# Multi-head cross-attention, then a product-key expert feed-forward layer with residuals

A Trainium2 kernel in raw Bass, and a series of changes to it. Each change is traced through the code, then its result is given.

The kernel runs attention in `SLOTS` slots and the expert layer over `TILES` (16) tiles of 128 tokens, with one program per engine ordered by semaphores. For each tile the vector engine's `search` takes the top 16 of each half of the product keys, the pool engine adds them into `NC` (50) candidates per head, and `choose` marks the best 16 of those. `make_keys` packs a place code with the weight bits into `wkey` and with the expert number into `ikey`, `extract` sorts both by code, and `decode` unpacks them for `tok`. Tiles below `NA` (5) are chosen beside attention with constants in SBUF; later tiles read copies of the constants in `psum[5]`. Counters such as `st1`, `cnd`, `cix` and `key` order the engines, and `Steps` counts an engine's own instructions.

## The inputs

The reference program's inputs, by name, type and shape:

~~~text
x: float32 [4, 512, 256]
ctx_1024: float32 [4, 512, 256]
L0_xattn_Wq: float32 [256, 256]
L0_xattn_bq: float32 [256]
L0_xattn_Wk: float32 [256, 256]
L0_xattn_bk: float32 [256]
L0_xattn_Wv: float32 [256, 256]
L0_xattn_bv: float32 [256]
L0_xattn_Wo: float32 [256, 256]
L0_xattn_bo: float32 [256]
L0_ffn_norm_w: float32 [256]
L0_ffn_wq: float32 [256, 2048]
L0_ffn_keys: float32 [8, 64, 2, 128]
L0_ffn_expert_down: float32 [4096, 256]
L0_ffn_expert_up: float32 [4096, 256]
~~~

## The kernel

This version passes the check below. Parts that the changes do not touch are left out, as marked.

~~~python
import numpy as np
import concourse.bass as bass
from concourse import mybir
from contextlib import ExitStack
F32 = mybir.dt.float32
BF16 = mybir.dt.bfloat16
I32 = mybir.dt.int32
U32 = mybir.dt.uint32
ALU = mybir.AluOpType
ACT = mybir.ActivationFunctionType
AX = mybir.AxisListType
B, S, D = 4, 512, 256
NT = B * S
P = 128
KD = D // P
H, DK = 16, 16
HG = 4
NG = B * H // HG
TB = S // P
NSLOT = 6
QPART = (0, 0, 1, 1, 0, 2)
KPART = (0, 1, 0, 1, 2, 0)
SK = NSLOT * DK
MR = 2
EPS = 1e-5
FH, NK, TOPK = 8, 64, 16
NE = NK * NK
HP = FH * 2
JL = NE // P
TILES = NT // P
CH = 2
TC = CH * P
TK = 16
BPT = P // TK
PAIR = 2
OJB = 4
TP = TK // PAIR
ROWS = [TOPK // (a + 1) for a in range(TOPK)]
NC = sum(ROWS)
SEGS = []
for _a, _n in enumerate(ROWS):
    if SEGS and SEGS[-1][2] == _n:
        SEGS[-1] = (SEGS[-1][0], SEGS[-1][1] + 1, _n, SEGS[-1][3])
    else:
        SEGS.append((_a, 1, _n, sum(ROWS[:_a])))
GONE = float(np.float32(-3.0e38))
PBITS, LOW = 25, 7
TWO_ONES = float(np.uint32(0x3F803F80).view(np.float32))
class Arena:
    def __init__(self, tensor, words):
        self.tensor, self.words, self.at = tensor, words, 0
    def take(self, words, dt=F32):
        a = self.at
        self.at += (words + 7) // 8 * 8
        assert self.at <= self.words, self.at
        v = self.tensor[:, a:a + words]
        return v if dt == F32 else v.bitcast(dt)
def build(nc, x, ctx_in, Wq, bq, Wk, bk, Wv, bv, Wo, bo, norm_w, wq, keys, down, up, out):
    ctx = ExitStack()
    with ctx:
        def sem(name):
            return ctx.enter_context(nc.semaphore(name))
        parts_d = nc.dram_tensor("parts_d", (B, 2, 3, D, S), BF16, kind="Internal").ap()
        mrow_d = nc.dram_tensor("mrow_d", (NG, MR * HG, S), BF16, kind="Internal").ap()
        x1_d = nc.dram_tensor("x1_d", (NT, D), F32, kind="Internal").ap()
        xn_d = nc.dram_tensor("xn_d", (P, KD, NT + P), F32, kind="Internal").ap()
        downT_d = nc.dram_tensor("downT_d", (P, KD, JL, P), F32, kind="Internal").ap()
        tok_d = nc.dram_tensor("tok_d", (TILES * P, 5 * P), BF16, kind="Internal").ap()
        WORDS = 53200
        mem = Arena(ctx.enter_context(nc.sbuf_tensor("mem", [P, WORDS], F32)), WORDS)
        psum = [ctx.enter_context(nc.psum_tensor(f"bank{i}", [P, 512], F32)) for i in range(8)]
        wqk = mem.take(KD * HP * NK).rearrange("p (k n) -> p k n", k=KD)
        identf = mem.take(P)
        identb = mem.take(P // 2, BF16)
        xs = mem.take(KD * P).rearrange("p (k t) -> p k t", k=KD)
        sim = mem.take(HP * NK)
        s16 = mem.take(HP * TOPK).rearrange("p (h c n) -> p h c n", h=FH, c=2)
        i16 = mem.take(HP * TOPK, I32).rearrange("p (h c n) -> p h c n", h=FH, c=2)
        iw = mem.take(HP * TOPK, I32).rearrange("p (h c n) -> p h c n", h=FH, c=2)
        one = mem.take(1)
        place_of = mem.take(2, I32)
        left = [mem.take(NK) for _ in range(2)]
        cand, c1, taken = (mem.take(FH * NC).rearrange("p (h n) -> p h n", h=FH) for _ in range(3))
        pair = mem.take(2 * FH * NC).rearrange("p (k h n) -> p k h n", k=2, h=FH)
        wkey, ikey = pair[:, 0], pair[:, 1]
        cidx = mem.take(FH * NC, I32).rearrange("p (h n) -> p h n", h=FH)
        pcode = mem.take(FH * NC, I32).rearrange("p (h n) -> p h n", h=FH)
        best = mem.take(FH * 16).rearrange("p (h n) -> p h n", h=FH)
        kA, kB = (mem.take(FH * TOPK).rearrange("p (h n) -> p h n", h=FH) for _ in range(2))
        wA, eH, eL = (mem.take(P, I32) for _ in range(3))
        wf = mem.take(P)
        wpos = mem.take(P)
        wres = mem.take(P)
        tok = mem.take(5 * P // 2, BF16).rearrange("p (c n) -> p c n", c=5)
        tokS = mem.take(5 * P // 2, BF16)
        iota = mem.take(P * PAIR // 2, BF16).rearrange("p (c t) -> p c t", c=P)
        mark = mem.at
# ... lines 98 to 138 left out
        rstd = [mem.take(TB) for _ in range(2)]
        half = mem.take(TB)
        half_exp = mem.take(1)
        st6e = mem.take(CH * 6).rearrange("p (t c) -> p t c", t=CH)
# ... lines 143 to 158 left out
        SLOTS = NG + 2
        NA = 5
        LAST = NA - 1
        TASKS = ([("search", h) for h in range(FH)] +  [("choose", s) for s in range(4)] +
                 [("keys", 0)] + [("extract", s) for s in range(4)])
        def spread(n_tiles, first, steps):
            n = n_tiles * len(TASKS)
            return [(first + t * (steps - first) // n, t // len(TASKS), *TASKS[t % len(TASKS)]) for t in range(n)]
        def choice_start(tile):
            return 2 * HG + 2 * tile
# ... lines 169 to 205 left out
        END = [(0, "oT", NG - 1), (0, "aT", (B - 1, 0)), (0, "aT", (B - 1, 1)), (0, "o", (B - 1, 0)), (0, "o", (B - 1, 1)),
               (4, "yT", (B - 1, 0)), (5, "yT", (B - 1, 1)), (6, "tok", LAST)]
        SIM_AT = (2, 4)
# ... lines 209 to 211 left out
        def place(name, index):
            e = order[(name, index)]
            return e % 2, e // 2, psum[6 + e % 2]
        def wait_taken(eng, name, index):
            bank, n, _ = place(name, index)
            eng.wait_ge(misc_read[bank], n + 1)
        def wait_filled(eng, name, index):
            bank, n, ps = place(name, index)
            eng.wait_ge(misc_full[bank], n + 1)
            return ps, misc_read[bank]
# ... lines 222 to 255 left out
        HBN = 8
# ... lines 257 to 293 left out
        def pool_splits(b, n):
            return n // 2 if b == 0 else 4 * b + n - 2
        def parts_ready(eng, b, n):
            if b == 0 and n % 2:
                eng.wait_ge(split_own, 4 * (n // 2 + 1))
            else:
                eng.wait_ge(split, 4 * (pool_splits(b, n) + 1))
        def sim_filled(eng, tile):
            if isinstance(tile, int) and tile < NA:
                if tile >= 0:
                    wait_filled(eng, "sim", (tile, 1))
            else:
                eng.wait_ge(sim_mm, tile * 2 - (2 * NA - 2))
        def sim_taken(eng, tile, n):
            if isinstance(tile, int) and tile < NA:
                wait_taken(eng, "sim", (tile, n))
            else:
                eng.wait_ge(sim_ev, tile * 2 - (2 * NA - 1 - n))
        def tok_filled(eng, tile):
            if isinstance(tile, int) and tile < NA:
                if tile >= 0:
                    wait_filled(eng, "tok", tile)
            else:
                eng.wait_ge(tok_mm, tile - (NA - 1))
        def block_weighed(eng, c):
            at_least(eng, ow_rdy, c + 1)
        def product_made(eng, k, q):
            if q % 2:
                eng.wait_ge(m_pool, k * 8 + (q // 2 + 1))
            else:
                eng.wait_ge(m_rdy, k * 8 + (q // 2 + 1))
        def at_least(eng, s, value):
            if isinstance(value, int) and value <= 0:
                return
            eng.wait_ge(s, value)
        class Steps:
            def __init__(self, eng, s):
                self.eng, self.s, self.n = eng, s, 0
            def count(self, instruction):
                instruction.then_inc(self.s, 1)
                self.n += 1
                return self.n
            def after(self, n):
                self.eng.wait_ge(self.s, n)
            def all(self):
                if self.n:
                    self.after(self.n)
            def restart(self):
                if self.n:
                    self.after(self.n)
                    self.eng.sem_clear(self.s)
                    self.n = 0
        def runs(eng, run):
            run(-1, 3, NA, 4, -1)
            run(2, 4, NA + 4, TILES - NA - 4, 2)
            run(6, 1, TILES, 0, 6)
            run(7, 1, TILES, 0, 7)
            run(8, 1, TILES, 0, 8)
        def on(k, lo, hi):
            return k is None or lo <= k <= hi
        FEW = 3
# ... lines 355 to 378 left out
        def back(k, par, kk, q, lag):
            q -= lag
            if q >= 0:
                return k, par, kk, q
            return k - 1, 1 - par, None if kk is None else kk - 1, q + 16
        def by_block(numbers):
            return numbers[:, 0:P], numbers[:, P:5 * P].rearrange("p (b c t) -> p b c t", b=BPT, c=4)
        def weighing(q, tt):
            own = oj[q // OJB % 2][:, q % OJB * TP:(q % OJB + 1) * TP]
            i0 = own.unsqueeze(1).to_broadcast([P, 3, TP, JL, PAIR])
            w = by_block(tt)[1][:, q % BPT, 1:4, :].rearrange("p w (a t) -> p w a t", a=TP)
            return i0, w.unsqueeze(3).to_broadcast([P, 3, TP, JL, PAIR])
        def stack(g, w, s):
            b, r = g // HG, g % HG
            tile, n, c = (qst, 0, QPART[s]) if w == "q" else (kst, 1, KPART[s])
            rows = parts_d[b, n, c, r * HG * DK:(r + 1) * HG * DK, :]
            return tile[g % 4][s * DK:(s + 1) * DK], rows.rearrange("(h d) t -> d h t", d=DK)
        block = ctx.enter_context(nc.Block())
        @block.sync
        def _(sp):
            def load_weight(n, src, done):
                sp.dma_start(w_sb[n], src.rearrange("(k p) n -> p k n", p=P)).then_inc(done, 16)
            def load_x(b):
                if b >= 3:
                    wait_taken(sp, "o", (b - 3, 1))
                sp.dma_start(x_sb[b % 3], x[b].rearrange("(t p) d -> p t d", p=P)).then_inc(x_ld[b % 3], 16)
                if b >= 2:
                    wait_taken(sp, "cT", (b - 2, 1))
                sp.dma_start(c_sb[b % 2], ctx_in[b].rearrange("(t p) d -> p t d", p=P)).then_inc(c_ld[b % 2], 16)
            def store_parts(b, n):
                parts_ready(sp, b, n)
                dst = parts_d[b, n % 2, :, (n // 2) * P:(n // 2 + 1) * P, :].rearrange("c p t -> p c t")
                sp.dma_start(dst, part[n % 2]).then_inc(part_wr[n], 16)
# ... lines 412 to 420 left out
            def relay_max(g):
                wait_taken(sp, "max", g)
                sp.dma_start(mrow_d[g], mrow[g % 2][0:MR * HG, :]).then_inc(mr_wr[g % 2], 16)
                sp.wait_ge(mr_wr[g % 2], 16 * (g // 2 + 1))
                sp.dma_start(qst[g % 4][SK:SK + MR], mrow_d[g].rearrange("(c h) t -> c h t", c=MR)).then_inc(mr_ld[g % 4], 16)
# ... lines 426 to 437 left out
            def store_sum(b, e):
                n = 2 * b + e
                rows = slice(b * S + e * TC, b * S + (e + 1) * TC)
                sp.wait_ge(e_out, 2 * (n + 1))
                sp.dma_start(x1_d[rows, :].rearrange("(t p) d -> p t d", p=P), x1[e]).then_inc(x1_wr[e], 16)
            def store_normed(b, e):
                n = 2 * b + e
                rows = slice(b * S + e * TC, b * S + (e + 1) * TC)
                wait_taken(sp, "yT", (b, e))
                sp.dma_start(xn_d[:, :, rows], xnT[e]).then_inc(xn_wr[e], 16)
                if n == HBN - 1:
                    sp.dma_start(xn_d[:, :, NT:NT + P], xnT[e][:, :, TC - P:TC]).then_inc(xn_wr[e], 16)
            def load_sim_input(tile):
                if not isinstance(tile, int) or tile > 0:
                    sim_filled(sp, tile - 1)
                sp.dma_start(xs, xn_d[:, :, bass.ds(tile * P, P)]).then_inc(xs_ld, 16)
            def store_choice(tile):
                if isinstance(tile, int) and tile < NA:
                    wait_taken(sp, "tok", tile)
                else:
                    sp.wait_ge(tok_ev, tile - (NA - 1))
                sp.dma_start(tok_d[bass.ds(tile * P, P), :], tokS).then_inc(tok_wr, 16)
            load_x(0)
# ... lines 461 to 469 left out
            load_weight(3, Wo, o_ld)
            sp.dma_start(bo_sb, bo.rearrange("(o n) -> o n", o=1).to_broadcast([P, D])).then_inc(o_ld, 16)
            for k in range(KD):
                sp.dma_start(bvT[:, k:k + 1], bv[k * P:(k + 1) * P].rearrange("(p o) -> p o", o=1)).then_inc(o_ld, 16)
# ... lines 474 to 480 left out
            for g in range(SLOTS):
# ... lines 482 to 509 left out
                if g < JL // 2:
                    wait_taken(sp, "down", g)
                    sp.dma_start(downT_d[:, :, 2 * g:2 * g + 2, :], dT[g % 2]).then_inc(dT_wr[g % 2], 16)
                if g == choice_start(tile) and 1 <= tile <= NA:
                    store_choice(tile - 1)
            def load_choice(tile, r):
                if isinstance(tile, int):
                    block_weighed(sp, (tile - 3) * BPT - 1)
                    block_weighed(sp, (tile - 3) * BPT - 2)
                    at_least(sp, oh_rdy, (tile - 3) * BPT)
                sp.wait_ge(tok_wr, (tile + 1) * 16)
                sp.dma_start(tokT[r], tok_d[bass.ds(tile * P, P), :]).then_inc(tokT_ld[r], 16)
            JQ = JL // 4
            def load_down(i):
                sp.dma_start(downT[:, :, i * JQ:(i + 1) * JQ, :], downT_d[:, :, i * JQ:(i + 1) * JQ, :]).then_inc(dt_ld[i], 16)
            def load_up(i):
                src = up.rearrange("(p j) d -> p j d", j=JL)[:, i * JQ:(i + 1) * JQ, :]
                sp.dma_start(up_sb[:, i * JQ:(i + 1) * JQ, :], src).then_inc(up_ld[i], 16)
# ... lines 528 to 531 left out
            load_choice(1, 1)
            load_sim_input(NA)
            load_down(0)
            load_down(1)
# ... lines 536 to 573 left out
                        load_choice(k * 2 + 3, 3 if par == 0 else 1)
                    if q == 15 and on(kk, -1, 5):
                        load_choice(k * 2 + 4, 0 if par == 0 else 2)
            runs(sp, run)
            sp.wait_ge(out_wr, 8 * 16)
        @block.gpsimd
        def _(pool):
            nc.gpsimd.memset(identf, 0.0).then_inc(consts, 1)
            nc.gpsimd.memset(ones, 1.0).then_inc(consts, 1)
            nc.gpsimd.memset(half, -0.5).then_inc(consts, 1)
            nc.gpsimd.memset(place_of[:, 0:1], NK << LOW).then_inc(econst, 1)
            nc.gpsimd.memset(place_of[:, 1:2], 1 << LOW).then_inc(econst, 1)
            nc.gpsimd.memset(one, 1.0).then_inc(econst, 1)
            nc.gpsimd.iota(pcode, pattern=[[0, FH], [1, NC]], base=8, channel_multiplier=0).then_inc(econst, 1)
            pool.wait_ge(consts, 3)
            nc.gpsimd.affine_select(out=identf, in_=identf, compare_op=ALU.not_equal, fill=1.0, base=0,
                                    pattern=[[-1, P]], channel_multiplier=1).then_inc(consts, 1)
            pool.wait_ge(consts, 4)
            nc.gpsimd.tensor_copy(identb, identf).then_inc(consts, 1)
            steps = Steps(pool, pool_step)
            def each_segment(o, first, second):
                heads = o.shape[1]
                for a, rows, n, at in SEGS:
                    i0 = first[:, :, a:a + rows].unsqueeze(3).to_broadcast([P, heads, rows, n])
                    i1 = second[:, :, 0:n].unsqueeze(2).to_broadcast([P, heads, rows, n])
                    to = o[:, :, at:at + rows * n].rearrange("p h (a b) -> p h a b", a=rows)
                    if rows == 1:
                        to, i0, i1 = to[:, :, 0, :], i0[:, :, 0, :], i1[:, :, 0, :]
                    yield to, i0, i1
            HH = FH // 2
            def candidates(u, half):
                heads = slice(half * HH, (half + 1) * HH)
                at_least(pool, st1, u * FH + (half + 1) * HH)
                if half == 0:
                    at_least(pool, key, u)
                for to, i0, i1 in each_segment(cand[:, heads], s16[:, heads, 0, :], s16[:, heads, 1, :]):
                    nc.gpsimd.tensor_tensor(to, i0, i1, ALU.add).then_inc(cnd, 1)
            def expert_numbers(u):
                if isinstance(u, int) and u == 0:
                    pool.wait_ge(pcd, 1)
                    pool.wait_ge(econst, 4)
                at_least(pool, key, u)
                steps.all()
                n0 = steps.count(nc.gpsimd.tensor_tensor(iw, i16, place_of.unsqueeze(1).unsqueeze(3)
                                                         .to_broadcast([P, FH, 2, TOPK]), ALU.mult))
                steps.after(n0)
                for to, i0, i1 in each_segment(cidx, iw[:, :, 0, :], iw[:, :, 1, :]):
                    nc.gpsimd.tensor_tensor(to, i0, i1, ALU.add).then_inc(cix, 1)
            def weight_parts(v):
                w, c = wpos, tok
                pool.wait_ge(dec_w, v + 1)
                tok_filled(pool, v - 1)
                steps.all()
                n = steps.count(nc.gpsimd.tensor_tensor(w, wf, one.to_broadcast([P, P]), ALU.mult))
                steps.after(n)
                n = steps.count(nc.gpsimd.tensor_scalar(w, w, 0.0, None, ALU.max))
                steps.after(n)
                n = steps.count(nc.gpsimd.tensor_copy(c[:, 2, :], w))
                steps.after(n)
                n = steps.count(nc.gpsimd.tensor_tensor(wres, w, c[:, 2, :], ALU.subtract))
                steps.after(n)
                n = steps.count(nc.gpsimd.tensor_copy(c[:, 3, :], wres))
                steps.after(n)
                nc.gpsimd.tensor_tensor(c[:, 4, :], wres, c[:, 3, :], ALU.subtract).then_inc(wsp, 1)
            def first_rstd(b):
                pool.wait_ge(ln_stat, 8 * (b + 1))
                nc.gpsimd.tensor_scalar(rstd[0], mv[:, :, 1], EPS, None, ALU.add).then_inc(ln_rstd, 1)
                pool.wait_ge(ln_rstd, 2 * b + 1)
                nc.gpsimd.tensor_tensor(rstd[1], rstd[0], half, ALU.pow).then_inc(ln_rstd, 1)
            def split_projection(b, n):
                e = pool_splits(b, n)
# ... lines 645 to 655 left out
            def second_scale(n):
# ... lines 657 to 662 left out
                pool.wait_ge(e_scale, base + 1)
                nc.gpsimd.tensor_tensor(r, a, half[:, 0:CH], ALU.pow).then_inc(e_scale, 1)
                pool.wait_ge(e_scale, base + 2)
                nc.gpsimd.tensor_tensor(v1, mve[:, :, 1], r, ALU.mult).then_inc(e_scale, 1)
                pool.wait_ge(e_scale, base + 3)
                nc.gpsimd.tensor_tensor(v2, v1, r, ALU.mult).then_inc(e_scale, 1)
                pool.wait_ge(e_scale, base + 4)
                nc.gpsimd.tensor_scalar(v3, v2, EPS, None, ALU.add).then_inc(e_scale, 1)
                pool.wait_ge(e_scale, base + 5)
                nc.gpsimd.tensor_tensor(v2, v3, half[:, 0:CH], ALU.pow).then_inc(e_scale, 1)
                pool.wait_ge(e_scale, base + 6)
                nc.gpsimd.tensor_tensor(s2, v2, r, ALU.mult).then_inc(e_fin, 1)
            def shift_x(b, t):
                if b == 0 and t == 0:
                    pool.wait_ge(o_ld, 6 * 16)
                pool.wait_ge(ln_out, 4 * (b + 1))
                nc.gpsimd.tensor_tensor(x_sb[b % 3][:, t, :], x_sb[b % 3][:, t, :], bo_sb, ALU.add).then_inc(x_bo, 1)
            def set_ones(i):
                pool.wait_ge(consts, 5 + i)
                two = kst[i][SK:SK + MR].rearrange("p h t -> p (h t)").bitcast(F32)
                nc.gpsimd.memset(two, TWO_ONES).then_inc(consts, 1)
# ... lines 684 to 692 left out
            numbers = p_sb[2].rearrange("p h t -> p (h t)")[:, 0:P * PAIR].bitcast(I32).rearrange("p (c t) -> p c t", c=P)
            nc.gpsimd.iota(numbers, pattern=[[1, P], [0, PAIR]], base=0, channel_multiplier=0).then_inc(iconst, 1)
            pool.wait_ge(iconst, 1)
            nc.gpsimd.tensor_copy(iota, numbers).then_inc(iconst, 1)
            for g in range(SLOTS):
                b, r = g // HG, g % HG
# ... lines 699 to 721 left out
            def end(q):
                if q in (0, 1):
                    second_scale(2 * (B - 1) + q)
                if q == 3:
                    weight_parts(LAST)
            def weigh(c, par, q):
                pool.wait_ge(oj_rdy, c // OJB + 1)
                at_least(pool, c_mm, c - 1)
                i0, i1 = weighing(q, tokT[2 * (1 - par) + q // BPT])
                nc.gpsimd.tensor_tensor(ow[q % 2], i0, i1, ALU.mult).then_inc(ow_rdy, 1)
            def weigh_hidden(k, par, q):
                pool.wait_ge(g_act, k * 16 + (q + 1))
                if q == 1:
                    pool.wait_ge(c_ev, (k + 1) * 16)
                nc.gpsimd.tensor_tensor(gm[q % 4], gm[q % 4], coef[par][:, 2 * q:2 * q + 2, :], ALU.mult)\
                  .then_inc(m_pool, 1)
# ... lines 738 to 756 left out
        def _(act):
            act.wait_ge(consts, 2)
            nc.scalar.activation(half_exp, ones[:, 0:1], ACT.Exp).then_inc(table, 1)
            def copy_numbers(ps, done):
                lows, rest = by_block(tokS)
                src = ps[:, 0:5 * P // 2].bitcast(BF16)
                nc.scalar.copy(lows, src[:, 0:P])
                nc.scalar.copy(rest, src[:, P:5 * P].rearrange("p (c b t) -> p b c t", c=4, b=BPT)).then_inc(done, 1)
            def take(name, index):
# ... lines 766 to 818 left out
                elif name == "sim":
                    tile, n = index
                    if tile and n == 0:
                        act.wait_ge(st1, FH * tile)
                    nc.scalar.copy(sim[:, n * 512:(n + 1) * 512], ps[:, :]).then_inc(done, 1)
                elif name == "tok":
# ... lines 825 to 838 left out
            def probabilities(g, i):
# ... lines 840 to 844 left out
                if quad == 2 and hh == 0:
                    act.wait_ge(iconst, 2)
                nc.scalar.activation(p_sb[quad % 3][:, hh, :], psum[3 + n % 2][:, :], ACT.Exp, scale=DK ** -0.5)\
                  .then_inc(p_ready, 1)
            def take_average(g):
                act.wait_ge(pv_done, 4 * (g + 1))
                if g >= 2:
                    bank, n, _ = place("oT", g - 2)
                    act.wait_ge(misc_full[bank], n + 1)
                nc.scalar.copy(oT[g % 2], psum[5][:, :]).then_inc(o_ev, 1)
            for _, name, index in before:
                take(name, index)
# ... lines 857 to 870 left out
            def take_sim(tile, n):
                act.wait_ge(sim_mm, tile * 2 - (2 * NA - 1 - n))
                if n == 0:
                    at_least(act, st1, tile * FH)
                nc.scalar.copy(sim[:, n * 512:(n + 1) * 512], psum[0][:, :]).then_inc(sim_ev, 1)
            def take_tok(tile):
                tok_filled(act, tile)
                act.wait_ge(tok_wr, tile * 16)
                copy_numbers(psum[1], tok_ev)
            def gelu(g, q):
                act.wait_ge(g_mm, g + 1)
                bank = psum[4 + 3 * (q % 2)][:, :]
                if q % 2:
                    at_least(act, o_mm, g - 3)
                    nc.scalar.activation(gm[q % 4], bank.rearrange("p (j t) -> p j t", j=2), ACT.Gelu).then_inc(g_act, 1)
                else:
                    nc.scalar.activation(bank, bank, ACT.Gelu).then_inc(g_act, 1)
            def take_coef(k, par, q):
                act.wait_ge(c_mm, (k + 1) * 16 + (q + 1))
                if q == 0:
                    at_least(act, m_rdy, k * 8)
                    at_least(act, m_pool, k * 8)
                src = psum[2 + q % 2][:, :].rearrange("p (t j) -> p j t", j=JL)
                nc.scalar.copy(coef[1 - par][:, :, q * TK:(q + 1) * TK], src).then_inc(c_ev, 1)
            def take_out(k):
                act.wait_ge(o_mm, k * 16)
                nc.scalar.copy(outT, psum[6][:, :].rearrange("p (k t) -> p k t", k=KD)).then_inc(ot_ev, 1)
            def end(q):
                for _, name, index in [e for e in END if e[0] == q]:
                    take(name, index)
                if q - 1 in SIM_AT:
                    take_sim(NA, SIM_AT.index(q - 1))
            def run(*where):
                for q, k, par, kk, now in walk(*where):
# ... lines 905 to 913 left out
                    for tile in now["turn"]:
                        take_tok(tile)
                    for tile, n in now["mult"]:
                        take_sim(tile, n)
            runs(act, run)
        @block.vector
        def _(dve):
# ... lines 921 to 930 left out
            def first_norm_apply(b):
                dve.wait_ge(ln_rstd, 2 * (b + 1))
                dve.wait_ge(ln_stat, 8 * (b + 1))
                if b:
                    wait_filled(dve, "xT", (b - 1, 1))
                for t in range(TB):
                    nc.vector.tensor_scalar(xn_sb[:, t, :], x_sb[b % 3][:, t, :], mv[:, t, 0:1], rstd[1][:, t:t + 1],
                                            ALU.subtract, ALU.mult).then_inc(ln_out, 1)
            def max_parts(g):
                m, n = mpart[g % 2], nmx[g % 2]
                dve.wait_ge(s_max, 16 * (g + 1))
                if g >= 2:
                    wait_filled(dve, "max", g - 2)
                nc.vector.tensor_copy(m[:, :, 0, :], n).then_inc(mp_done, 1)
                dve.wait_ge(mp_done, 3 * g + 1)
# ... lines 946 to 948 left out
            def normalise(g):
# ... lines 950 to 958 left out
                o = attn[:, :, r * HG * DK:(r + 1) * HG * DK].rearrange("p t (h c) -> p t h c", h=HG)
                nc.vector.tensor_tensor(o, v[:, :, :, 0:DK], rden.unsqueeze(3).to_broadcast([P, TB, HG, DK]), ALU.mult)\
                  .then_inc(done, 1)
            def residual(b, e):
# ... lines 963 to 976 left out
                    nc.vector.bn_aggr(mve[:, t, :], st6e[:, t, :]).then_inc(e_stat, 1)
            def second_norm(b, e):
                n = 2 * b + e
                if n == 0:
                    dve.wait_ge(split_own, 8)
                dve.wait_ge(e_fin, n + 1)
                dve.wait_ge(e_stat, 4 * (n + 1))
                if b:
                    wait_filled(dve, "yT", (b - 1, e))
                for t in range(CH):
                    nc.vector.tensor_scalar(y_sb[e][:, t, :], x1[e][:, t, :], mve[:, t, 0:1], chain[5][:, t:t + 1],
                                            ALU.subtract, ALU.mult).then_inc(e_out, 1)
            dve.wait_ge(econst, 4)
            nc.vector.tensor_scalar(pcode, pcode, PBITS, None, ALU.logical_shift_left).then_inc(pcd, 1)
            def bits(ap):
                return ap.bitcast(I32)
            steps = Steps(dve, dve_step)
            HH = FH // 2
            top_at, low_at, kept_at = {}, {}, {}
            def search(tile, h):
                if h % (FH // 2) == 0:
                    sim_taken(dve, tile, 2 * h // FH)
                if h == 0:
                    at_least(dve, cix, tile * len(SEGS))
                s, i = s16, i16.bitcast(U32)
                src = [sim[:, (2 * h + c) * NK:(2 * h + c + 1) * NK] for c in range(2)]
                top = [steps.count(nc.vector.max(s[:, h, c, 0:8], src[c])) for c in range(2)]
                for c in range(2):
                    steps.after(top[c])
                    steps.count(nc.vector.max_index(i[:, h, c, 0:8], s[:, h, c, 0:8], src[c]))
                cut = [steps.count(nc.vector.match_replace(left[c], s[:, h, c, 0:8], src[c], GONE)) for c in range(2)]
                top = []
                for c in range(2):
                    steps.after(cut[c])
                    top.append(steps.count(nc.vector.max(s[:, h, c, 8:16], left[c])))
                steps.after(top[0])
                steps.count(nc.vector.max_index(i[:, h, 0, 8:16], s[:, h, 0, 8:16], left[0]))
                steps.after(top[1])
                nc.vector.max_index(i[:, h, 1, 8:16], s[:, h, 1, 8:16], left[1]).then_inc(st1, 1)
            def choose(v, s):
                hs = (2 * s, 2 * s + 1)
                if s % 2 == 0:
                    dve.wait_ge(cnd, v * (2 * len(SEGS)) + (s // 2 + 1) * len(SEGS))
                a = [steps.count(nc.vector.max(best[:, h, 0:8], cand[:, h, :])) for h in hs]
                b = []
                for n, h in enumerate(hs):
                    steps.after(a[n])
                    b.append(steps.count(nc.vector.match_replace(c1[:, h, :], best[:, h, 0:8], cand[:, h, :], GONE)))
                c = []
                for n, h in enumerate(hs):
                    steps.after(b[n])
                    c.append(steps.count(nc.vector.max(best[:, h, 8:16], c1[:, h, :])))
                for n, h in enumerate(hs):
                    steps.after(c[n])
                    steps.count(nc.vector.match_replace(c1[:, h, :], best[:, h, 8:16], c1[:, h, :], GONE))
            def make_keys(v):
                c, w, ik = bits(cand), bits(wkey), bits(ikey)
                dve.wait_ge(cix, v * len(SEGS) + len(SEGS))
                steps.all()
                if isinstance(v, int) and v < NA:
                    mark, code = taken, pcode.bitcast(F32)
                else:
                    mark = psum[0][:, 0:FH * NC].rearrange("p (h n) -> p h n", h=FH)
                    code = place_code.unsqueeze(1).to_broadcast([P, FH, NC])
                at = steps.count(nc.vector.scalar_tensor_tensor(mark, c1, GONE, code, ALU.is_equal, ALU.mult))
                steps.after(at)
                steps.count(nc.vector.scalar_tensor_tensor(w, c, LOW, bits(mark), ALU.logical_shift_right, ALU.bitwise_or))
                low = steps.count(nc.vector.scalar_tensor_tensor(bits(mark), c, (1 << LOW) - 1, bits(mark), ALU.bitwise_and,
                                                                 ALU.bitwise_or))
                steps.after(low)
                nc.vector.tensor_tensor(ik, bits(mark), cidx, ALU.bitwise_or).then_inc(key, 1)
            def first_keys(v):
                if isinstance(v, int) and v < NA:
                    return kA, taken[:, 0:HH]
                return (psum[5][:, 184:184 + P].rearrange("p (h n) -> p h n", h=FH),
                        psum[5][:, 312:312 + HH * NC].rearrange("p (h n) -> p h n", h=HH))
            def extract(v, s):
                wtop, low = first_keys(v)
                def tops(half, lo):
                    return [steps.count(nc.vector.max(o[:, h, lo:lo + 8], k[:, h, :]))
                            for h in range(half * HH, (half + 1) * HH) for k, o in ((wkey, wtop), (ikey, kB))][-1]
                def below(half):
                    hs = slice(half * HH, (half + 1) * HH)
                    steps.after(top_at[half])
                    low_at[half] = steps.count(nc.vector.tensor_tensor(
                        low, wkey[:, hs], wtop[:, hs, 7:8].to_broadcast([P, HH, NC]), ALU.is_lt))
                def keep(half):
                    hs = slice(half * HH, (half + 1) * HH)
                    steps.after(low_at[half])
                    kept_at[half] = steps.count(nc.vector.tensor_tensor(
                        pair[:, :, hs], pair[:, :, hs], low.unsqueeze(1).to_broadcast([P, 2, HH, NC]), ALU.mult))
                if s == 0:
                    dve.wait_ge(key, v + 1)
                    steps.all()
                    top_at[0] = tops(0, 0)
                elif s == 1:
                    top_at[1] = tops(1, 0)
                    below(0)
                elif s == 2:
                    keep(0)
                    steps.after(kept_at[0])
                    below(1)
                    tops(0, 8)
                else:
                    keep(1)
                    steps.after(kept_at[1])
                    tops(1, 8)
            def decode(v):
                a = bits(first_keys(v)[0].rearrange("p h n -> p (h n)"))
                b = bits(kB.rearrange("p h n -> p (h n)"))
                at_least(dve, wsp, v)
                tok_filled(dve, v - 1)
                steps.all()
                wa = steps.count(nc.vector.tensor_scalar(wA, a, (1 << PBITS) - 1, LOW, ALU.bitwise_and,
                                                         ALU.logical_shift_left))
                steps.count(nc.vector.tensor_scalar(eH, b, LOW + 5, P - 1, ALU.logical_shift_right, ALU.bitwise_and))
                el = steps.count(nc.vector.tensor_scalar(eL, b, LOW, JL - 1, ALU.logical_shift_right, ALU.bitwise_and))
                steps.after(wa)
                nc.vector.scalar_tensor_tensor(bits(wf), b, (1 << LOW) - 1, wA, ALU.bitwise_and, ALU.bitwise_or)\
                  .then_inc(dec_w, 1)
                steps.after(el)
                steps.count(nc.vector.tensor_copy(tok[:, 1, :], eH))
                nc.vector.tensor_copy(tok[:, 0, :], eL).then_inc(dec, 1)
            def choose_experts(tile, kind, i):
                if kind == "search":
                    search(tile, i)
                elif kind == "candidates":
                    return
                elif kind == "choose":
                    choose(tile, i)
                elif kind == "keys":
                    make_keys(tile)
                else:
# ... lines 1110 to 1128 left out
            for g in range(SLOTS):
                b, r = g // HG, g % HG
                for i in range(16):
                    if i == 0 and 1 <= g <= NG:
                        max_parts(g - 1)
                    if g < NG:
                        n = 16 * g + i
                        dve.wait_ge(s_full, n + 1)
                        nc.vector.tensor_reduce(nmx[g % 2][:, i % TB, i // TB:i // TB + 1], psum[n % 3][:, :], AX.X,
                                                ALU.max, negate=True).then_inc(s_max, 1)
                    if i == 3 and r == 0 and b + 1 < B:
                        first_norm(b + 1)
# ... lines 1141 to 1151 left out
                        choose_experts(tile, kind, n)
            normalise(NG - 1)
            def end(q):
                if q in (2, 3):
                    second_norm(B - 1, q - 2)
                if q in (1, 2):
                    residual(B - 1, q - 1)
                if q in (1, 2):
                    choose_experts(LAST, *TASKS[len(TASKS) - 3 + q])
            dve.wait_ge(iconst, 2)
            dve.wait_ge(o_ev, NG)
            nc.vector.tensor_copy(psum[5][:, 0:P], iota.rearrange("p c t -> p (c t)").bitcast(F32)).then_inc(iconst, 1)
            nc.vector.tensor_copy(psum[5][:, P:P + NC], pcode[:, 0, :].bitcast(F32)).then_inc(iconst, 1)
            dve.wait_ge(iconst, 4)
            place_code = psum[5][:, P:P + NC]
            numbers = psum[5][:, 0:P].bitcast(BF16).rearrange("p (c t) -> p c t", c=P)
            def one_hots(k, par, kk, q):
                c, r = (k + 1) * 16 + q, 2 * (1 - par) + q // BPT
                if q % BPT == 0:
                    dve.wait_ge(tokT_ld[r], ((k + 1) * 2 + q // BPT) * 4 + (16 - 4 * r))
                tt = tokT[r]
                if q % OJB == 0:
                    block_weighed(dve, c - OJB - 1)
                    low = by_block(tt)[0][:, q % BPT * TK:(q % BPT + OJB) * TK].rearrange("p (a t) -> p a t", t=PAIR).unsqueeze(2)
                    nc.vector.tensor_tensor(oj[q // OJB % 2], low.to_broadcast([P, OJB * TP, JL, PAIR]),
                                            numbers[:, 0:JL, :].unsqueeze(1).to_broadcast([P, OJB * TP, JL, PAIR]),
                                            ALU.is_equal).then_inc(oj_rdy, 1)
                at_least(dve, c_mm, c - 1)
                high = by_block(tt)[1][:, q % BPT, 0, :].rearrange("p (a t) -> p a t", a=TP).unsqueeze(2)
                nc.vector.tensor_tensor(oh[q % 2], high.to_broadcast([P, TP, P, PAIR]),
                                        numbers[:, 0:P, :].unsqueeze(1).to_broadcast([P, TP, P, PAIR]),
                                        ALU.is_equal).then_inc(oh_rdy, 1)
            def weigh_hidden(k, par, q):
                dve.wait_ge(g_act, k * 16 + (q + 1))
                if q == 0:
                    dve.wait_ge(c_ev, (k + 1) * 16)
                at_least(dve, o_mm, k * 16 + (q - 3))
                nc.vector.tensor_tensor(gm[q % 4], psum[4 + 3 * (q % 2)][:, :].rearrange("p (j t) -> p j t", j=2),
                                        coef[par][:, 2 * q:2 * q + 2, :], ALU.mult).then_inc(m_rdy, 1)
            def add_residual(k):
                dve.wait_ge(fin_mm, k)
                dve.wait_ge(xr_ld, k * 16)
                nc.vector.tensor_tensor(xr, psum[1][:, :].rearrange("p (t d) -> p t d", t=CH), xr, ALU.add)\
                  .then_inc(fin_add, 1)
            def run(*where):
# ... lines 1197 to 1211 left out
        def _(pe):
            def mm(o, l, r, first=True, last=True):
                return nc.tensor.matmul(o, l, r, start=first, stop=last)
            def turn(o, i, ident):
                return nc.tensor.transpose(o, i, ident)
            def event(name, index):
                bank, n, ps = place(name, index)
                if n:
                    pe.wait_ge(misc_read[bank], n)
                if name in ("xT", "cT"):
# ... lines 1222 to 1227 left out
                    for k in range(KD):
                        for t in range(CH):
                            last = turn(ps[:, k * TC + t * P:k * TC + (t + 1) * P],
                                        src[:, e * CH + t, k * P:(k + 1) * P], identf)
                elif name == "proj":
                    b, n4 = index
                    if b == 0 and n4 == 0:
# ... lines 1235 to 1238 left out
                    for k in range(KD):
                        last = mm(ps[:, :], w[:, k, n4 // 2 * P:(n4 // 2 + 1) * P], src[:, k, :], k == 0, k == KD - 1)
                elif name == "v":
                    b, e = index
                    wait_taken(pe, "cT", (b, e))
# ... lines 1244 to 1322 left out
            def scores(g, i):
                n = 16 * g + i
                if i == 0:
                    pe.wait_ge(st_ld[g % 4], 2 * NSLOT * 16 * (g // 4 + 1))
                if n >= 3:
                    pe.wait_ge(s_max, n - 2)
                hh, t = i // TB, i % TB
                mm(psum[n % 3][:, :], qst[g % 4][0:SK, hh, t * P:(t + 1) * P], kst[g % 4][0:SK, hh, :]).then_inc(s_full, 1)
            def turned_scores(g, i):
                n = 16 * g + i
# ... lines 1333 to 1433 left out
            def end(q):
                for _, name, index in [e for e in END if e[0] == q]:
                    event(name, index)
                if q in SIM_AT:
                    similarities(NA, SIM_AT.index(q))
# ... lines 1439 to 1457 left out
_INS = ["x", "ctx_1024", "L0_xattn_Wq", "L0_xattn_bq", "L0_xattn_Wk", "L0_xattn_bk", "L0_xattn_Wv", "L0_xattn_bv",
        "L0_xattn_Wo", "L0_xattn_bo", "L0_ffn_norm_w", "L0_ffn_wq", "L0_ffn_keys", "L0_ffn_expert_down",
        "L0_ffn_expert_up"]
def kernel(**inputs):
# ... lines 1462 to 1465 left out
    for name in _INS:
        a = np.ascontiguousarray(inputs[name])
        arrays[f"in_{name}"] = a
        args.append(nc.dram_tensor(f"in_{name}", a.shape, mybir.dt.from_np(a.dtype), kind="ExternalInput").ap())
    out = nc.dram_tensor("out_0", (B, S, D), F32, kind="ExternalOutput").ap()
# ... lines 1471 to 1474 left out
~~~

## The check

Each version is built for the chip and then run in the instruction-level simulator with its race detector on. The run must end, and the outputs must be finite and agree with the reference within bounds. A version can fail by a data race (a PSUM bank conflict among them), a semaphore race, a deadlock, NaN or inf, wrong values, a read of memory that it has not written, or a refusal by the build. The simulator fills memory that was never written with NaN and refuses most reads of bytes that still belong to an earlier tile.

## Change 1, to the kernel above

~~~diff
--- before.py
+++ after.py
@@ -1161,9 +1161,9 @@
             dve.wait_ge(iconst, 2)
             dve.wait_ge(o_ev, NG)
             nc.vector.tensor_copy(psum[5][:, 0:P], iota.rearrange("p c t -> p (c t)").bitcast(F32)).then_inc(iconst, 1)
-            nc.vector.tensor_copy(psum[5][:, P:P + NC], pcode[:, 0, :].bitcast(F32)).then_inc(iconst, 1)
+            nc.vector.tensor_copy(psum[5][:, 256:256 + NC], pcode[:, 0, :].bitcast(F32)).then_inc(iconst, 1)
             dve.wait_ge(iconst, 4)
-            place_code = psum[5][:, P:P + NC]
+            place_code = psum[5][:, 256:256 + NC]
             numbers = psum[5][:, 0:P].bitcast(BF16).rearrange("p (c t) -> p c t", c=P)
             def one_hots(k, par, kk, q):
                 c, r = (k + 1) * 16 + q, 2 * (1 - par) + q // BPT
~~~

The change moves the copy of `pcode` that `place_code` names in `psum[5]` from the columns starting at `P` to the columns starting at 256. Two things are to be checked: whether `place_code` is disjoint from the `psum[5]` columns that `first_keys` gives to `extract`, and whether `make_keys` finds the copied codes intact in `place_code` for every tile from `NA` on.

`NC` is 50 and `HH` is 4. For tiles from `NA` on, `first_keys` returns `psum[5][:, 184:184 + P]`, columns 184 to 311, as `wtop`, and columns 312 to 511 as `low`. `place_code` now names columns 256 to 305, so all fifty of its columns lie inside `wtop`. The two are not disjoint.

The codes are copied once, after `dve.wait_ge(o_ev, NG)`. With 16 columns a head, `tops(1, 0)` writes eight columns each from 248, 264, 280 and 296, and `tops(1, 8)` writes eight each from 256, 272, 288 and 304. Together they cover 256 to 305. Tile `NA` builds its keys from intact codes, and its own `extract` then replaces every code with a sorted weight key.

`TASKS` puts the next tile's `("keys", 0)` after that. There `make_keys` multiplies the `ALU.is_equal` mask by old weight keys and ORs the product into `wkey` and `ikey`, whose low bits `decode` reads as weight and expert number. Every later tile therefore selects wrong experts with wrong weights.

Verdict: it gives wrong values.

Result: the version gave wrong values.

~~~text
output 0 (4, 512, 256): relative error 5.639e+00 (under 2e-2 is asked for); farthest at (3, 496, 157): -2750.885498046875 for -17.462905883789062
~~~

## Change 2, to the kernel above

~~~diff
--- before.py
+++ after.py
@@ -1068,21 +1068,17 @@
                 if s == 0:
                     dve.wait_ge(key, v + 1)
                     steps.all()
-                    top_at[0] = tops(0, 0)
-                elif s == 1:
-                    top_at[1] = tops(1, 0)
-                    below(0)
-                elif s == 2:
-                    keep(0)
-                    steps.after(kept_at[0])
-                    below(1)
-                    tops(0, 8)
-                else:
-                    keep(1)
-                    steps.after(kept_at[1])
-                    tops(1, 8)
+                both = [(k, o, h) for h in (2 * s, 2 * s + 1) for k, o in ((wkey, kA), (ikey, kB))]
+                a = [steps.count(nc.vector.max(o[:, h, 0:8], k[:, h, :])) for k, o, h in both]
+                b = []
+                for n, (k, o, h) in enumerate(both):
+                    steps.after(a[n])
+                    b.append(steps.count(nc.vector.match_replace(k[:, h, :], o[:, h, 0:8], k[:, h, :], 0.0)))
+                for n, (k, o, h) in enumerate(both):
+                    steps.after(b[n])
+                    steps.count(nc.vector.max(o[:, h, 8:16], k[:, h, :]))
             def decode(v):
-                a = bits(first_keys(v)[0].rearrange("p h n -> p (h n)"))
+                a = bits(kA.rearrange("p h n -> p (h n)"))
                 b = bits(kB.rearrange("p h n -> p (h n)"))
                 at_least(dve, wsp, v)
                 tok_filled(dve, v - 1)
@@ -1161,9 +1157,9 @@
             dve.wait_ge(iconst, 2)
             dve.wait_ge(o_ev, NG)
             nc.vector.tensor_copy(psum[5][:, 0:P], iota.rearrange("p c t -> p (c t)").bitcast(F32)).then_inc(iconst, 1)
-            nc.vector.tensor_copy(psum[5][:, P:P + NC], pcode[:, 0, :].bitcast(F32)).then_inc(iconst, 1)
+            nc.vector.tensor_copy(psum[5][:, 256:256 + NC], pcode[:, 0, :].bitcast(F32)).then_inc(iconst, 1)
             dve.wait_ge(iconst, 4)
-            place_code = psum[5][:, P:P + NC]
+            place_code = psum[5][:, 256:256 + NC]
             numbers = psum[5][:, 0:P].bitcast(BF16).rearrange("p (c t) -> p c t", c=P)
             def one_hots(k, par, kk, q):
                 c, r = (k + 1) * 16 + q, 2 * (1 - par) + q // BPT
~~~

The change rewrites `extract` to take each head's two groups of eight with `max` and an in-place `match_replace`, keeps the first keys in `kA` for every tile, and moves `place_code` to column 256. Two things are to be checked: whether `match_replace` with 0.0 leaves exactly the other eight chosen keys on top, and whether columns 256 to `256 + NC` of `psum[5]` have no other writer.

`choose` leaves `GONE` at sixteen places of each head's 50 in `c1`, and `make_keys` puts a code only there. Place n has code (8 + n) << 25: distinct, at least 2^28, sign bit clear. Elsewhere `wkey` holds `cand` shifted right by 7, below 2^25, and `ikey` holds 7 low bits and `cidx`, at most 4095 << 7. Such positive floats sort as their bits, so the first `max` takes the eight highest codes, `match_replace` matches only those eight, and 0.0 sinks below the eight still coded. `steps.after(a[n])` and `steps.after(b[n])` separate the three instructions, and heads `2 * s` and `2 * s + 1` over four steps cover all eight.

The diff leaves the call of `first_keys` in `extract` feeding only helpers that are no longer called and takes it out of `decode`, so results go to `kA` and `kB` in SBUF. `steps.all()` at `s == 0` waits for the counted `wA` read of `kA`. In `psum[5]`, `dve.wait_ge(o_ev, NG)` follows all 16 averages, and `numbers` ends at column 127. Similarities, `tok`, coefficients, hidden values and output are read from banks 0, 1, 2 and 3, 4 and 7, and 6. Columns 256 to 305 keep their codes.

Verdict: it passes the check.

Result: the version passed the check.

## Change 3, on top of change 2

~~~diff
--- before.py
+++ after.py
@@ -77,12 +77,11 @@
         s16 = mem.take(HP * TOPK).rearrange("p (h c n) -> p h c n", h=FH, c=2)
         i16 = mem.take(HP * TOPK, I32).rearrange("p (h c n) -> p h c n", h=FH, c=2)
         iw = mem.take(HP * TOPK, I32).rearrange("p (h c n) -> p h c n", h=FH, c=2)
+        gate = mem.take(2)
         one = mem.take(1)
         place_of = mem.take(2, I32)
         left = [mem.take(NK) for _ in range(2)]
-        cand, c1, taken = (mem.take(FH * NC).rearrange("p (h n) -> p h n", h=FH) for _ in range(3))
-        pair = mem.take(2 * FH * NC).rearrange("p (k h n) -> p k h n", k=2, h=FH)
-        wkey, ikey = pair[:, 0], pair[:, 1]
+        cand, c1, taken, wkey, ikey = (mem.take(FH * NC).rearrange("p (h n) -> p h n", h=FH) for _ in range(5))
         cidx = mem.take(FH * NC, I32).rearrange("p (h n) -> p h n", h=FH)
         pcode = mem.take(FH * NC, I32).rearrange("p (h n) -> p h n", h=FH)
         best = mem.take(FH * 16).rearrange("p (h n) -> p h n", h=FH)
@@ -583,6 +582,7 @@
             nc.gpsimd.memset(half, -0.5).then_inc(consts, 1)
             nc.gpsimd.memset(place_of[:, 0:1], NK << LOW).then_inc(econst, 1)
             nc.gpsimd.memset(place_of[:, 1:2], 1 << LOW).then_inc(econst, 1)
+            nc.gpsimd.memset(gate, 0.0).then_inc(econst, 1)
             nc.gpsimd.memset(one, 1.0).then_inc(econst, 1)
             nc.gpsimd.iota(pcode, pattern=[[0, FH], [1, NC]], base=8, channel_multiplier=0).then_inc(econst, 1)
             pool.wait_ge(consts, 3)
@@ -611,7 +611,7 @@
             def expert_numbers(u):
                 if isinstance(u, int) and u == 0:
                     pool.wait_ge(pcd, 1)
-                    pool.wait_ge(econst, 4)
+                    pool.wait_ge(econst, 5)
                 at_least(pool, key, u)
                 steps.all()
                 n0 = steps.count(nc.gpsimd.tensor_tensor(iw, i16, place_of.unsqueeze(1).unsqueeze(3)
@@ -986,18 +986,19 @@
                 for t in range(CH):
                     nc.vector.tensor_scalar(y_sb[e][:, t, :], x1[e][:, t, :], mve[:, t, 0:1], chain[5][:, t:t + 1],
                                             ALU.subtract, ALU.mult).then_inc(e_out, 1)
-            dve.wait_ge(econst, 4)
+            dve.wait_ge(econst, 5)
             nc.vector.tensor_scalar(pcode, pcode, PBITS, None, ALU.logical_shift_left).then_inc(pcd, 1)
             def bits(ap):
                 return ap.bitcast(I32)
             steps = Steps(dve, dve_step)
-            HH = FH // 2
-            top_at, low_at, kept_at = {}, {}, {}
             def search(tile, h):
                 if h % (FH // 2) == 0:
                     sim_taken(dve, tile, 2 * h // FH)
+                    if h:
+                        nc.vector.tensor_copy(gate[:, 0:1], gate[:, 1:2])
                 if h == 0:
                     at_least(dve, cix, tile * len(SEGS))
+                    nc.vector.tensor_copy(gate[:, 0:1], gate[:, 1:2])
                 s, i = s16, i16.bitcast(U32)
                 src = [sim[:, (2 * h + c) * NK:(2 * h + c + 1) * NK] for c in range(2)]
                 top = [steps.count(nc.vector.max(s[:, h, c, 0:8], src[c])) for c in range(2)]
@@ -1017,6 +1018,7 @@
                 hs = (2 * s, 2 * s + 1)
                 if s % 2 == 0:
                     dve.wait_ge(cnd, v * (2 * len(SEGS)) + (s // 2 + 1) * len(SEGS))
+                    nc.vector.tensor_copy(gate[:, 0:1], gate[:, 1:2])
                 a = [steps.count(nc.vector.max(best[:, h, 0:8], cand[:, h, :])) for h in hs]
                 b = []
                 for n, h in enumerate(hs):
@@ -1045,26 +1047,7 @@
                                                                  ALU.bitwise_or))
                 steps.after(low)
                 nc.vector.tensor_tensor(ik, bits(mark), cidx, ALU.bitwise_or).then_inc(key, 1)
-            def first_keys(v):
-                if isinstance(v, int) and v < NA:
-                    return kA, taken[:, 0:HH]
-                return (psum[5][:, 184:184 + P].rearrange("p (h n) -> p h n", h=FH),
-                        psum[5][:, 312:312 + HH * NC].rearrange("p (h n) -> p h n", h=HH))
             def extract(v, s):
-                wtop, low = first_keys(v)
-                def tops(half, lo):
-                    return [steps.count(nc.vector.max(o[:, h, lo:lo + 8], k[:, h, :]))
-                            for h in range(half * HH, (half + 1) * HH) for k, o in ((wkey, wtop), (ikey, kB))][-1]
-                def below(half):
-                    hs = slice(half * HH, (half + 1) * HH)
-                    steps.after(top_at[half])
-                    low_at[half] = steps.count(nc.vector.tensor_tensor(
-                        low, wkey[:, hs], wtop[:, hs, 7:8].to_broadcast([P, HH, NC]), ALU.is_lt))
-                def keep(half):
-                    hs = slice(half * HH, (half + 1) * HH)
-                    steps.after(low_at[half])
-                    kept_at[half] = steps.count(nc.vector.tensor_tensor(
-                        pair[:, :, hs], pair[:, :, hs], low.unsqueeze(1).to_broadcast([P, 2, HH, NC]), ALU.mult))
                 if s == 0:
                     dve.wait_ge(key, v + 1)
                     steps.all()
~~~

The change adds a `gate` buffer with small vector copies after waits, raises the `econst` waits to 5, splits `pair` into separate `wkey` and `ikey`, and deletes unused `extract` helpers. Two things are to be checked: whether the `gate` copies are ordered after its memset and free of races with each other, and whether every remaining use resolves without `pair`, `HH` and `first_keys`.

The pool engine now makes five increments of `econst`: two memsets of `place_of`, `memset(gate, 0.0)`, `memset(one, 1.0)` and the `iota`. The vector engine issues `dve.wait_ge(econst, 5)` before any call of `search` or `choose`, so the memset of `gate` is complete before the first copy. Each copy reads column 1, which the memset alone fills, and writes column 0, which no copy reads. Between two copies stand a counted `max` and a `steps.after` on it, in a queue that the Trainium skill's PSUM page calls strict FIFO. The copies carry no `then_inc`, so no count shifts, and the pool's own wait for 5 equals the five increments.

`wkey` and `ikey` become separate blocks of 400 words with the same `[P, 8, 50]` view, and `make_keys` and `extract` index them by those names. `pair`, `HH`, `top_at`, `low_at` and `kept_at` were used by `tops`, `below`, `keep` and `first_keys`, all deleted. `decode` already reads `kA`, `search` writes `FH // 2` itself, and `candidates` on the pool engine has its own `HH`. Every remaining name in the printed lines resolves.

Verdict: it passes the check.

Result: the version passed the check.

## Change 4, on top of change 3

~~~diff
--- before.py
+++ after.py
@@ -611,7 +611,7 @@
             def expert_numbers(u):
                 if isinstance(u, int) and u == 0:
                     pool.wait_ge(pcd, 1)
-                    pool.wait_ge(econst, 5)
+                    pool.wait_ge(econst, 4)
                 at_least(pool, key, u)
                 steps.all()
                 n0 = steps.count(nc.gpsimd.tensor_tensor(iw, i16, place_of.unsqueeze(1).unsqueeze(3)
~~~

The change lowers the `econst` wait in the pool engine's `expert_numbers` from 5 to 4, while five instructions still increment `econst`. Two things are to be checked: whether the waits on `pcd` and `econst` together order the writes of `place_of` before the multiply that fills `iw`, and whether the memset of `one` is complete before `weight_parts` reads it.

In `expert_numbers` at `u == 0` the pool engine first executes `pool.wait_ge(pcd, 1)`. The increment of `pcd` is attached to the vector engine's shift of `pcode`, which that engine issues only after `dve.wait_ge(econst, 5)`. `econst` receives exactly five increments: two from the memsets of `place_of`, then `gate`, `one` and the `iota`. Passing the `pcd` wait therefore means that all five have completed, and the following wait for 4 is already satisfied. The chain from both `place_of` memsets through `econst`, the shift and `pcd` ends ahead of the multiply into `iw`, so the lower number loses no edge. `cidx` is then formed from `iw` after `steps.after(n0)`.

`weight_parts` multiplies `wf` by `one` after `pool.wait_ge(dec_w, v + 1)`. `dec_w` is incremented by `decode` on the vector engine, whose program stands behind the same `dve.wait_ge(econst, 5)`. The memset of `one` is one of those five increments, so it is complete before `dec_w` can rise. Both constants are read only after they are written.

Verdict: it passes the check.

Result: the version passed the check.

## Change 5, on top of change 3

~~~diff
--- before.py
+++ after.py
@@ -986,11 +986,13 @@
                 for t in range(CH):
                     nc.vector.tensor_scalar(y_sb[e][:, t, :], x1[e][:, t, :], mve[:, t, 0:1], chain[5][:, t:t + 1],
                                             ALU.subtract, ALU.mult).then_inc(e_out, 1)
-            dve.wait_ge(econst, 5)
+            dve.wait_ge(econst, 4)
             nc.vector.tensor_scalar(pcode, pcode, PBITS, None, ALU.logical_shift_left).then_inc(pcd, 1)
             def bits(ap):
                 return ap.bitcast(I32)
             steps = Steps(dve, dve_step)
+            HH = FH // 2
+            top_at, low_at, kept_at = {}, {}, {}
             def search(tile, h):
                 if h % (FH // 2) == 0:
                     sim_taken(dve, tile, 2 * h // FH)
~~~

The change lowers the vector engine's `econst` wait before the shift of `pcode` from 5 to 4 and restores the definitions of `HH`, `top_at`, `low_at` and `kept_at`. Two things are to be checked: whether `econst` at 4 guarantees that the `iota` into `pcode` has finished before the shift, and whether later readers of `econst` constants, `expert_numbers` included, remain ordered after their writes.

The pool engine issues its five `econst` instructions in this order: `place_of[:, 0:1]`, `place_of[:, 1:2]`, `gate`, `one`, and last `nc.gpsimd.iota(pcode, ...)`. The fourth increment comes from the memset of `one`, and the `iota` supplies the fifth. With `dve.wait_ge(econst, 4)` the vector engine is released when `one` is done, while the `iota` has still to fill the `FH * NC` = 400 words of `pcode`.

The next vector instruction is `nc.vector.tensor_scalar(pcode, pcode, PBITS, None, ALU.logical_shift_left)`, which reads all of `pcode`. No wait between the release and this shift covers the `iota`, and no earlier instruction gives `pcode` a value. The shift therefore reads words of `mem` that have never been written, which the check refuses.

At the second place, `expert_numbers` keeps `pool.wait_ge(econst, 5)` before it reads `place_of`, so that reader stays ordered. The restored `HH` and the three empty dictionaries issue no instruction. The version stops at the shift, near the start of the vector engine's program, before any tile is searched.

Verdict: it reads memory that it has not written, or goes out of bounds.

Result: the version read memory that it had not written, or went out of bounds.

~~~text
RuntimeError: Attempt to read data for sbuf tensor mem (id: 6) accessed memory that's uninitialized
~~~
